# A change to a kernel

A Trainium2 kernel in raw Bass. Each change is traced through the code before it is run; then its result is given, and at the end why.

## The inputs

From the reference program:

~~~python
kernel_name = 'mk_dlrm_tower_d1_rec_r8_782db6'
~~~

The reference program's inputs, by name, type and shape:

~~~text
dense_ctx: float32 [2048, 16]
ids: int32 [2048, 32]
tbl_0: float32 [125000, 64]
tbl_1: float32 [1000, 64]
tbl_2: float32 [1000, 64]
tbl_3: float32 [1250, 64]
tbl_4: float32 [12500, 64]
tbl_5: float32 [1000, 64]
tbl_6: float32 [1250, 64]
tbl_7: float32 [12500, 64]
tbl_8: float32 [1250, 64]
tbl_9: float32 [1000, 64]
tbl_10: float32 [12500, 64]
tbl_11: float32 [1250, 64]
tbl_12: float32 [125000, 64]
tbl_13: float32 [125000, 64]
tbl_14: float32 [12500, 64]
tbl_15: float32 [12500, 64]
tbl_16: float32 [1000, 64]
tbl_17: float32 [12500, 64]
tbl_18: float32 [1000, 64]
tbl_19: float32 [1250, 64]
tbl_20: float32 [1000, 64]
tbl_21: float32 [12500, 64]
tbl_22: float32 [12500, 64]
tbl_23: float32 [1250, 64]
tbl_24: float32 [1000, 64]
tbl_25: float32 [1250, 64]
tbl_26: float32 [1000, 64]
tbl_27: float32 [1000, 64]
tbl_28: float32 [1000, 64]
tbl_29: float32 [1250, 64]
tbl_30: float32 [1000, 64]
tbl_31: float32 [1250, 64]
W_top1: float32 [544, 512]
b_top1: float32 [512]
W_top2: float32 [512, 256]
b_top2: float32 [256]
W_top3: float32 [256, 1]
L0_rec_kernels: float32 [496, 64, 64]
~~~

## The kernel

This version passes the check below.

~~~python
from contextlib import ExitStack
import concourse.bass as bass
from concourse import mybir
B, F, D = 2048, 32, 64
DENSE, H1, H2 = 16, 512, 256
HALVES = 2
HB = B // HALVES
NB = 512
CH = HB // NB
TILES = HB // 128
STAGES = F // 2
START = 1
P = 128
def pair_index(i, j):
    return i * F - i * (i + 1) // 2 + j - i - 1
def make_slots():
    slots = []
    for s in range(F):
        i = F - 1 - s
        slots.append((s, None))
        slots += [(s, m) for m in range(F // 2 - 1, (i + 1) // 2 - 1, -1)]
    return slots
SLOTS = make_slots()
NS = len(SLOTS)
UNITS = [(s, m) for s, m in SLOTS if m is not None]
NU = len(UNITS)
UNIT_OF = {}
SLOT_OF = []
for _k, (_s, _m) in enumerate(SLOTS):
    if _m is not None:
        UNIT_OF[_k] = len(SLOT_OF)
        SLOT_OF.append(_k)
FIRST = [SLOTS.index((s, None)) for s in range(F)]
UNITS_UPTO = [sum(1 for s, _ in UNITS if s <= t) for t in range(F)]
BLOCK = 32
BLOCKS = NS // BLOCK
ZROWS = 2 * NS
ZIN = ZROWS + DENSE
KC = (ZIN + P - 1) // P
KLAST = ZIN - (KC - 1) * P
KB = 4
KBATCH = NU // KB
KLEAD = 2
REDUCES = NS // 2
NEXT = HALVES - 1
assert HALVES == 2
AHEAD = 2
STAGE_AT = {FIRST[2 * a - 1 - (a >= 8) - (a >= 11)]: a for a in range(AHEAD, STAGES)}
assert len(STAGE_AT) == STAGES - AHEAD
NEXT_AT = {226: 0, 242: 1}
SPLIT_AT = [0] + [FIRST[s] + min(2, sum(1 for t, _ in UNITS if t == s)) for s in range(F - 1)]
def z_row(k, t):
    b, kk = divmod(k, BLOCK)
    return b * 2 * BLOCK + (kk % 2) * BLOCK + 2 * (kk // 2) + t
def dlrm_tower(nc, ids, tables, kmat, dense_t, w1, b1, w2, b2, w3, out):
    fp32, fp32r, i32 = mybir.dt.float32, mybir.dt.float32r, mybir.dt.int32
    ALU = mybir.AluOpType
    ACT = mybir.ActivationFunctionType
    z_dram = nc.dram_tensor("z_scratch", (ZROWS, B), fp32).ap()
    ctx = ExitStack()
    with ctx:
        def sb(name, shape, dt=fp32):
            return ctx.enter_context(nc.sbuf_tensor(name, shape, dt))
        def pb(name, shape, dt=fp32):
            return ctx.enter_context(nc.psum_tensor(name, shape, dt))
        def sem(name):
            return ctx.enter_context(nc.semaphore(name))
        x_t = sb("x_t", [P, HALVES, STAGES, HB])
        idx = sb("idx", [P, F * TILES], i32)
        gathered = sb("gathered", [P, 2, TILES, 2, D])
        x_dup = sb("x_dup", [P, 4, HB])
        x_split = sb("x_split", [P, 2, HB], fp32r)
        k_raw = sb("k_raw", [P, 2, KB * P])
        k_high = sb("k_high", [P, 4, KB * P], fp32r)
        k_low = sb("k_low", [P, 4, KB * P], fp32r)
        prod = sb("prod", [P, 4, HB])
        z_out = sb("z_out", [P, 2, NB])
        ident = sb("ident", [P, P])
        sel = sb("sel", [P, 2 * BLOCK - 2])
        b1_sb = sb("b1_sb", [P, H1 // P])
        b2_sb = sb("b2_sb", [P, H2 // P])
        w3_sb = sb("w3_sb", [P, H2 // P])
        room = x_t[:, 0, :, :].rearrange("p a b -> p (a b)")
        at = [0]
        def take(n):
            at[0] += n
            assert at[0] <= STAGES * HB
            return room[:, at[0] - n:at[0]]
        w1_sb = take(KC * H1).rearrange("p (k n) -> p k n", k=KC)
        w2_sb = take(H1 // P * H2).rearrange("p (k n) -> p k n", k=H1 // P)
        z_sb = take(2 * KC * NB).rearrange("p (r k n) -> p r k n", r=2, k=KC)
        h1_sb = take(2 * (H1 // P) * NB).rearrange("p (r k n) -> p r k n", r=2, k=H1 // P)
        h2_sb = take(2 * (H2 // P) * NB).rearrange("p (r k n) -> p r k n", r=2, k=H2 // P)
        y_sb = gathered[0:1, :, :, :, :].rearrange("p a t f d -> p (a t f d)")[:, 0:B]
        m_ps = pb("m_ps", [P, 2, HB])
        acc = pb("acc", [P, 2, NB])
        tr = pb("tr", [P, CH, NB])
        consts_ready = sem("consts_ready")
        zeroed = sem("zeroed")
        sel_zeroed = sem("sel_zeroed")
        idx_loaded = sem("idx_loaded")
        stage_gathered = [sem(f"stage_gathered{r}") for r in range(2)]
        transposed = sem("transposed")
        xt_ready = sem("xt_ready")
        dup_loaded = [sem(f"dup_loaded{r}") for r in range(4)]
        x_high_ready = sem("x_high_ready")
        x_ready = sem("x_ready")
        k_loaded = [sem(f"k_loaded{r}") for r in range(2)]
        k_high_ready = sem("k_high_ready")
        k_ready = sem("k_ready")
        unit_done = sem("unit_done")
        prod_ready = sem("prod_ready")
        reduced = sem("reduced")
        z_ready = sem("z_ready")
        z_stored = [sem(f"z_stored{r}") for r in range(2)]
        small_loaded = sem("small_loaded")
        pool_turn = sem("pool_turn")
        dup_started = sem("dup_started")
        store_started = sem("store_started")
        weights_loaded = sem("weights_loaded")
        z_loaded = [sem(f"z_loaded{r}") for r in range(2)]
        h1_ready = sem("h1_ready")
        h2_ready = sem("h2_ready")
        y_summed = sem("y_summed")
        y_ready = sem("y_ready")
        y_stored = sem("y_stored")
        STAGE_INCS = (STAGES // 2) * 2 * TILES * 16
        MLP = B // NB
        STORES = [len(range(r, BLOCKS, 2)) for r in range(2)]
        h1_summed = sem("h1_summed")
        h2_summed = sem("h2_summed")
        def h1_ps(c, n):
            return m_ps[:, n // 2, (n % 2) * NB:(n % 2 + 1) * NB]
        def h2_ps(c, n):
            return acc[:, n, :]
        def y_ps(c):
            return tr[0:1, c % 2, :]
        block = ctx.enter_context(nc.Block())
        @block.gpsimd
        def _(pool):
            nc.gpsimd.memset(ident[:], 0.0).then_inc(zeroed, 1)
            pool.wait_ge(zeroed, 1)
            nc.gpsimd.affine_select(out=ident[:], in_=ident[:], compare_op=ALU.not_equal, fill=1.0,
                                    base=0, pattern=[[-1, P]], channel_multiplier=1).then_inc(consts_ready, 1)
            def load_ids(h, after):
                for r in range(2) if after else ():
                    pool.wait_ge(stage_gathered[r], h * STAGE_INCS)
                    pool.sem_inc(pool_turn, 1)
                pool.dma_start(idx[:], ids[h, :, :]).then_inc(idx_loaded, 16)
                pool.wait_ge(idx_loaded, 16 * h + 16)
                pool.sem_inc(pool_turn, 1)
            def gather(h, a, first=False):
                if not first:
                    pool.wait_ge(transposed, (h * STAGES + a - 1) * CH + START)
                    pool.sem_inc(pool_turn, 1)
                for t in range(TILES):
                    for f in range(2):
                        field = 2 * (STAGES - 1 - a) + f
                        col = (2 * a + f) * TILES + t
                        nc.gpsimd.indirect_dma_start(
                            out=gathered[:, a % 2, t, f, :], out_offset=None, in_=tables[field],
                            in_offset=bass.IndirectOffsetOnAxis(ap=idx[:, col:col + 1], axis=0),
                        ).then_inc(stage_gathered[a % 2], 16)
            load_ids(0, False)
            for a in range(AHEAD):
                gather(0, a, first=True)
            with pool.Fori(0, HALVES) as h:
                for a in range(AHEAD, STAGES):
                    gather(h, a)
                with pool.If(h < HALVES - 1):
                    load_ids(NEXT, True)
                    for a in range(AHEAD):
                        gather(NEXT, a)
        @block.sync
        def _(sp):
            sp.dma_start(b1_sb[:], b1).then_inc(small_loaded, 16)
            sp.dma_start(b2_sb[:], b2).then_inc(small_loaded, 16)
            sp.dma_start(w3_sb[:], w3).then_inc(small_loaded, 16)
            with sp.Fori(0, HALVES) as h:
                def load_k(kb):
                    sp.wait_ge(k_ready, h * KBATCH + (kb - 1 if kb >= 2 else 0) + START)
                    for half in range(2):
                        sp.dma_start(k_raw[half * D:half * D + D, kb % 2, :],
                                     kmat[:, kb * KB * P:(kb + 1) * KB * P]).then_inc(k_loaded[kb % 2], 16)
                def dup_x(s):
                    i = F - 1 - s
                    sp.wait_ge(x_ready, h * F + (s - 3 if s >= 4 else 0) + START)
                    sp.sem_inc(dup_started, 1)
                    sp.wait_ge(reduced, h * REDUCES + (FIRST[s - 4] // 2 + 1 if s >= 4 else 0) + START)
                    sp.sem_inc(dup_started, 1)
                    sp.wait_ge(xt_ready, h * (CH * STAGES) + CH * (s // 2 + 1) + START)
                    sp.sem_inc(dup_started, 1)
                    lo = (i % 2) * D
                    for half in range(2):
                        sp.dma_start(x_dup[half * D:half * D + D, s % 4, :],
                                     x_t[lo:lo + D, h, s // 2, :]).then_inc(dup_loaded[s % 4], 16)
                def store_z(b):
                    sp.wait_ge(z_ready, h * BLOCKS + b + 1 + START)
                    sp.sem_inc(store_started, 1)
                    for g in range(4):
                        row = b * 2 * BLOCK + (g // 2) * BLOCK
                        sp.dma_start(z_dram[row:row + BLOCK, bass.ds(h * HB + (g % 2) * NB, NB)],
                                     z_out[g * BLOCK:(g + 1) * BLOCK, b % 2, :]).then_inc(z_stored[b % 2], 16)
                for kb in range(KLEAD):
                    load_k(kb)
                for s in range(2 * AHEAD):
                    dup_x(s)
                for k in range(NS):
                    if k in STAGE_AT:
                        dup_x(2 * STAGE_AT[k])
                        dup_x(2 * STAGE_AT[k] + 1)
                    u = UNIT_OF.get(k)
                    if u is not None and u % KB == 0 and u // KB + KLEAD < KBATCH:
                        load_k(u // KB + KLEAD)
                    if k % BLOCK == 8 and k > BLOCK:
                        store_z(k // BLOCK - 1)
                store_z(BLOCKS - 1)
            sp.wait_ge(prod_ready, NU + START)
            sp.dma_start(w1_sb[:, 0:KC - 1, :], w1[0:(KC - 1) * P, :].rearrange("(k p) n -> p k n", p=P)).then_inc(weights_loaded, 16)
            sp.dma_start(w1_sb[0:KLAST, KC - 1, :], w1[(KC - 1) * P:ZIN, :]).then_inc(weights_loaded, 16)
            sp.dma_start(w2_sb, w2.rearrange("(k p) n -> p k n", p=P)).then_inc(weights_loaded, 16)
            for c in range(MLP):
                if c >= 2:
                    sp.wait_ge(h1_summed, (c - 1) * (H1 // P))
                cols = slice(c * NB, (c + 1) * NB)
                if c % CH == 0:
                    h = c // CH
                    for r in range(2):
                        sp.wait_ge(z_stored[r], START + (h + 1) * STORES[r] * 64)
                sp.dma_start(z_sb[:, c % 2, 0:KC - 1, :],
                             z_dram[0:(KC - 1) * P, cols].rearrange("(k p) n -> p k n", p=P)).then_inc(z_loaded[c % 2], 16)
                sp.dma_start(z_sb[0:KLAST - DENSE, c % 2, KC - 1, :], z_dram[(KC - 1) * P:ZROWS, cols]).then_inc(z_loaded[c % 2], 16)
                sp.dma_start(z_sb[KLAST - DENSE:KLAST, c % 2, KC - 1, :], dense_t[:, cols]).then_inc(z_loaded[c % 2], 16)
            sp.wait_ge(y_ready, MLP)
            sp.dma_start(out, y_sb).then_inc(y_stored, 16)
            sp.wait_ge(y_stored, 16)
        @block.scalar
        def _(act):
            for s_ in (xt_ready, x_high_ready, k_high_ready, z_ready, z_stored[0], z_stored[1]):
                act.sem_inc(s_, START)
            def keep_xt(h, a):
                for c in range(CH):
                    act.wait_ge(transposed, (h * STAGES + a) * CH + c + 1 + START)
                    nc.scalar.activation(x_t[:, h, a, c * NB:(c + 1) * NB], tr[:, c, :], ACT.Copy).then_inc(xt_ready, 1)
            for a in range(AHEAD):
                keep_xt(0, a)
            with act.Fori(0, HALVES) as h:
                def split_k(kb):
                    act.wait_ge(k_loaded[kb % 2], h * (32 * KBATCH // 2) + 32 * (kb // 2 + 1))
                    act.wait_ge(unit_done, h * NU + (KB * (kb - 3) if kb >= 4 else 0) + START)
                    nc.scalar.activation(k_high[:, kb % 4, :], k_raw[:, kb % 2, :], ACT.Copy).then_inc(k_high_ready, 1)
                def split_x(s):
                    act.wait_ge(dup_loaded[s % 4], h * (32 * F // 4) + 32 * (s // 4 + 1))
                    act.wait_ge(unit_done, h * NU + (UNITS_UPTO[s - 2] if s >= 2 else 0) + START)
                    act.wait_ge(x_ready, h * F + (s - 1 if s >= 2 else 0) + START)
                    nc.scalar.activation(x_split[:, s % 2, :], x_dup[:, s % 4, :], ACT.Copy).then_inc(x_high_ready, 1)
                def keep_z(b):
                    act.wait_ge(reduced, h * REDUCES + (b + 1) * BLOCK // 2 + START)
                    act.wait_ge(z_stored[b % 2], h * (64 * STORES[b % 2]) + 64 * (b // 2) + START)
                    nc.scalar.activation(z_out[:, b % 2, :], acc[:, b % 2, :], ACT.Copy).then_inc(z_ready, 1)
                for kb in range(KLEAD):
                    split_k(kb)
                for k in range(NS):
                    if k in STAGE_AT:
                        keep_xt(h, STAGE_AT[k])
                    if k in NEXT_AT:
                        with act.If(h < HALVES - 1):
                            keep_xt(NEXT, NEXT_AT[k])
                    u = UNIT_OF.get(k)
                    if u is not None and u % KB == 0 and u // KB + KLEAD < KBATCH:
                        split_k(u // KB + KLEAD)
                    for s in range(F):
                        if SPLIT_AT[s] == k:
                            split_x(s)
                    if k % BLOCK == 4 and k > BLOCK:
                        keep_z(k // BLOCK - 1)
                keep_z(BLOCKS - 1)
            act.wait_ge(small_loaded, 48)
            def keep_h1(c):
                if c >= 2:
                    act.wait_ge(h2_summed, (c - 1) * (H2 // P))
                for n in range(H1 // P):
                    act.wait_ge(h1_summed, c * (H1 // P) + n + 1)
                    last = nc.scalar.activation(h1_sb[:, c % 2, n, :], h1_ps(c, n), ACT.Relu,
                                                bias=b1_sb[:, n:n + 1])
                    last.then_inc(h1_ready, 1)
            def keep_h2(c):
                if c >= 2:
                    act.wait_ge(y_summed, c - 1)
                for n in range(H2 // P):
                    act.wait_ge(h2_summed, c * (H2 // P) + n + 1)
                    nc.scalar.activation(h2_sb[:, c % 2, n, :], h2_ps(c, n), ACT.Relu,
                                         bias=b2_sb[:, n:n + 1]).then_inc(h2_ready, 1)
            keep_h1(0)
            for c in range(MLP):
                if c + 1 < MLP:
                    keep_h1(c + 1)
                keep_h2(c)
        @block.vector
        def _(dve):
            for s_ in (x_ready, k_ready, prod_ready):
                dve.sem_inc(s_, START)
            nc.vector.memset(sel[:], 0.0).then_inc(sel_zeroed, 1)
            dve.wait_ge(sel_zeroed, 1)
            nc.vector.memset(sel[0:D, BLOCK - 2:BLOCK - 1], 1.0).then_inc(consts_ready, 1)
            nc.vector.memset(sel[D:P, BLOCK - 1:BLOCK], 1.0).then_inc(consts_ready, 1)
            with dve.Fori(0, HALVES) as h:
                def split_k(kb):
                    dve.wait_ge(k_high_ready, h * KBATCH + kb + 1 + START)
                    nc.vector.tensor_tensor(k_low[:, kb % 4, :], k_raw[:, kb % 2, :],
                                            k_high[:, kb % 4, :].bitcast(fp32), ALU.subtract).then_inc(k_ready, 1)
                def split_x(s):
                    dve.wait_ge(x_high_ready, h * F + s + 1 + START)
                    nc.vector.tensor_tensor(x_split[D:P, s % 2, :], x_dup[D:P, s % 4, :],
                                            x_split[D:P, s % 2, :].bitcast(fp32), ALU.subtract).then_inc(x_ready, 1)
                for kb in range(KLEAD):
                    split_k(kb)
                for k in range(NS):
                    u = UNIT_OF.get(k)
                    if u is not None:
                        m = SLOTS[k][1]
                        dve.wait_ge(unit_done, h * NU + u + 1 + START)
                        dve.wait_ge(reduced, h * REDUCES + (SLOT_OF[u - 4] // 2 + 1 if u >= 4 else 0) + START)
                        nc.vector.tensor_tensor(prod[:, u % 4, :], m_ps[:, u % 2, :],
                                                x_t[:, h, STAGES - 1 - m, :], ALU.mult).then_inc(prod_ready, 1)
                        if u % KB == 0 and u // KB + KLEAD < KBATCH:
                            split_k(u // KB + KLEAD)
                    for s in range(F):
                        if SPLIT_AT[s] == k:
                            split_x(s)
            for c in range(MLP):
                dve.wait_ge(y_summed, c + 1)
                nc.vector.tensor_copy(y_sb[0:1, c * NB:(c + 1) * NB], y_ps(c)).then_inc(y_ready, 1)
        @block.tensor
        def _(pe):
            for s_ in (transposed, unit_done, reduced):
                pe.sem_inc(s_, START)
            pe.wait_ge(consts_ready, 3)
            def transpose(h, a, first=False):
                pe.wait_ge(stage_gathered[a % 2], h * STAGE_INCS + (a // 2 + 1) * 2 * TILES * 16)
                for c in range(CH):
                    if not first:
                        pe.wait_ge(xt_ready, (h * STAGES + a - 1) * CH + c + 1 + START)
                    for t in range(NB // P):
                        last = nc.tensor.transpose(
                            tr[:, c, t * P:(t + 1) * P],
                            gathered[:, a % 2, c * (NB // P) + t, :, :].rearrange("p f d -> p (f d)"), ident[:])
                    last.then_inc(transposed, 1)
            for a in range(AHEAD):
                transpose(0, a, first=(a == 0))
            with pe.Fori(0, HALVES) as h:
                def multiply(k):
                    u, s = UNIT_OF[k], SLOTS[k][0]
                    if u % KB == 0:
                        pe.wait_ge(k_ready, h * KBATCH + u // KB + 1 + START)
                    if u == 0 or SLOTS[SLOT_OF[u - 1]][0] != s:
                        pe.wait_ge(x_ready, h * F + s + 1 + START)
                    pe.wait_ge(prod_ready, h * NU + (u - 1 if u >= 2 else 0) + START)
                    cols = slice((u % KB) * P, (u % KB + 1) * P)
                    for part, k_part in enumerate((k_high, k_low)):
                        for c in range(CH):
                            last = nc.tensor.matmul(m_ps[:, u % 2, c * NB:(c + 1) * NB], k_part[:, u // KB % 4, cols],
                                                    x_split[:, s % 2, c * NB:(c + 1) * NB],
                                                    start=(part == 0), stop=(part == 1))
                    last.then_inc(unit_done, 1)
                def reduce(t):
                    b, q = divmod(t, BLOCK // 2)
                    if q == 0:
                        pe.wait_ge(z_ready, h * BLOCKS + (b - 1 if b >= 2 else 0) + START)
                    for k in (2 * t, 2 * t + 1):
                        s, m = SLOTS[k]
                        if m is None:
                            pe.wait_ge(dup_loaded[s % 4], h * (32 * F // 4) + 32 * (s // 4 + 1))
                            data = x_dup[:, s % 4, :]
                        else:
                            pe.wait_ge(prod_ready, h * NU + UNIT_OF[k] + 1 + START)
                            data = prod[:, UNIT_OF[k] % 4, :]
                        for c in range(CH):
                            g = (k % 2) * 2 + c
                            last = nc.tensor.matmul(acc[g * BLOCK:(g + 1) * BLOCK, b % 2, :],
                                                    sel[:, BLOCK - 2 - 2 * q:2 * BLOCK - 2 - 2 * q],
                                                    data[:, c * NB:(c + 1) * NB],
                                                    start=(q == 0), stop=(q == BLOCK // 2 - 1))
                    last.then_inc(reduced, 1)
                for k in range(NS):
                    if k in STAGE_AT:
                        transpose(h, STAGE_AT[k])
                    if k in NEXT_AT:
                        with pe.If(h < HALVES - 1):
                            transpose(NEXT, NEXT_AT[k])
                    if k in UNIT_OF:
                        multiply(k)
                    if k % 2 == 1 and k > 1:
                        reduce(k // 2 - 1)
                reduce(REDUCES - 1)
            pe.wait_ge(weights_loaded, 48)
            pe.wait_ge(small_loaded, 48)
            pe.wait_ge(prod_ready, HALVES * NU + START)
            pe.wait_ge(z_ready, HALVES * BLOCKS + START)
            pe.wait_ge(xt_ready, HALVES * CH * STAGES + START)
            def layer1(c):
                pe.wait_ge(z_loaded[c % 2], 48 * (c // 2 + 1))
                for n in range(H1 // P):
                    if c:
                        pe.wait_ge(h1_ready, (c - 1) * (H1 // P) + n + 1)
                    for kc in range(KC):
                        rows = P if kc < KC - 1 else KLAST
                        last = nc.tensor.matmul(h1_ps(c, n), w1_sb[0:rows, kc, n * P:(n + 1) * P],
                                                z_sb[0:rows, c % 2, kc, :], start=(kc == 0), stop=(kc == KC - 1))
                    last.then_inc(h1_summed, 1)
            def layer2(c):
                pe.wait_ge(h1_ready, (c + 1) * (H1 // P))
                for n in range(H2 // P):
                    if c:
                        pe.wait_ge(h2_ready, (c - 1) * (H2 // P) + n + 1)
                    for kc in range(H1 // P):
                        last = nc.tensor.matmul(h2_ps(c, n), w2_sb[:, kc, n * P:(n + 1) * P],
                                                h1_sb[:, c % 2, kc, :], start=(kc == 0), stop=(kc == H1 // P - 1))
                    last.then_inc(h2_summed, 1)
            def layer3(c):
                pe.wait_ge(h2_ready, (c + 1) * (H2 // P))
                if c >= 2:
                    pe.wait_ge(y_ready, c - 1)
                for kc in range(H2 // P):
                    last = nc.tensor.matmul(y_ps(c), w3_sb[:, kc:kc + 1], h2_sb[:, c % 2, kc, :],
                                            start=(kc == 0), stop=(kc == H2 // P - 1))
                last.then_inc(y_summed, 1)
            layer1(0)
            for c in range(MLP):
                if c + 1 < MLP:
                    layer1(c + 1)
                layer2(c)
                layer3(c)
def kernel(**inputs):
    import numpy as np
    import concourse.bacc as bacc
    from concourse.bass_utils import run_bass_kernel_spmd
    ids = np.asarray(inputs["ids"])
    k_in = np.asarray(inputs["L0_rec_kernels"])
    w1_in = np.asarray(inputs["W_top1"])
    ids_l = ids.reshape(HALVES, TILES, P, STAGES, 2)[:, :, :, ::-1, :].transpose(0, 2, 3, 4, 1)
    k_l = np.zeros((D, NU, 2, D), k_in.dtype)
    w1_l = np.zeros((ZIN, H1), w1_in.dtype)
    for k, (s, m) in enumerate(SLOTS):
        i = F - 1 - s
        if m is None:
            w1_l[z_row(k, 0)] = w1_in[i]
            continue
        for t in range(2):
            if 2 * m + t > i:
                p = pair_index(i, 2 * m + t)
                k_l[:, UNIT_OF[k], t, :] = k_in[p]
                w1_l[z_row(k, t)] = w1_in[F + p]
    w1_l[ZROWS:] = w1_in[w1_in.shape[0] - DENSE:]
    arrays = {
        "ids": np.ascontiguousarray(ids_l).reshape(HALVES, P, F * TILES),
        "kmat": k_l.reshape(D, NU * P),
        "dense_t": np.ascontiguousarray(np.asarray(inputs["dense_ctx"]).T),
        "w1": w1_l,
        "b1": np.ascontiguousarray(np.asarray(inputs["b_top1"]).reshape(H1 // P, P).T),
        "w2": np.ascontiguousarray(inputs["W_top2"]),
        "b2": np.ascontiguousarray(np.asarray(inputs["b_top2"]).reshape(H2 // P, P).T),
        "w3": np.ascontiguousarray(np.asarray(inputs["W_top3"]).reshape(H2 // P, P).T),
    }
    for f in range(F):
        arrays[f"tbl_{f}"] = np.ascontiguousarray(inputs[f"tbl_{f}"])
    nc = bacc.Bacc("TRN2", target_bir_lowering=False, num_devices=1)
    aps = {name: nc.dram_tensor(f"in_{name}", a.shape, mybir.dt.from_np(a.dtype), kind="ExternalInput").ap()
           for name, a in arrays.items()}
    out = nc.dram_tensor("out_y", (1, B), mybir.dt.float32, kind="ExternalOutput").ap()
    dlrm_tower(nc, aps["ids"], [aps[f"tbl_{f}"] for f in range(F)], aps["kmat"], aps["dense_t"],
               aps["w1"], aps["b1"], aps["w2"], aps["b2"], aps["w3"], out)
    r = run_bass_kernel_spmd(nc, [{f"in_{n}": a for n, a in arrays.items()}], core_ids=[0])
    return np.asarray(r.results[0]["out_y"]).reshape(B, 1)
~~~

## The check

Each version is built for the chip and then run in the instruction-level simulator with its race detector on. The run must end, and the outputs must be finite and agree with the reference within bounds. A version can fail by a data race, a semaphore race, a deadlock, NaN or inf, wrong values, a read of memory that it has not written, or a refusal by the build. The simulator fills memory that was never written with NaN and refuses most reads of bytes that still belong to an earlier tile.

## Change 1, to the kernel above

~~~diff
--- before.py
+++ after.py
@@ -10,6 +10,7 @@
 TILES = HB // 128
 STAGES = F // 2
 START = 1
+MR = 3
 P = 128
 def pair_index(i, j):
     return i * F - i * (i + 1) // 2 + j - i - 1
@@ -48,7 +49,6 @@
 STAGE_AT = {FIRST[2 * a - 1 - (a >= 8) - (a >= 11)]: a for a in range(AHEAD, STAGES)}
 assert len(STAGE_AT) == STAGES - AHEAD
 NEXT_AT = {226: 0, 242: 1}
-SPLIT_AT = [0] + [FIRST[s] + min(2, sum(1 for t, _ in UNITS if t == s)) for s in range(F - 1)]
 def z_row(k, t):
     b, kk = divmod(k, BLOCK)
     return b * 2 * BLOCK + (kk % 2) * BLOCK + 2 * (kk // 2) + t
@@ -68,8 +68,9 @@
         x_t = sb("x_t", [P, HALVES, STAGES, HB])
         idx = sb("idx", [P, F * TILES], i32)
         gathered = sb("gathered", [P, 2, TILES, 2, D])
-        x_dup = sb("x_dup", [P, 4, HB])
-        x_split = sb("x_split", [P, 2, HB], fp32r)
+        x_high = sb("x_high", [P, HB], fp32r)
+        x_low = sb("x_low", [P, HB], fp32r)
+        x_split = sb("x_split", [P, 4, HB], fp32r)
         k_raw = sb("k_raw", [P, 2, KB * P])
         k_high = sb("k_high", [P, 4, KB * P], fp32r)
         k_low = sb("k_low", [P, 4, KB * P], fp32r)
@@ -92,9 +93,9 @@
         h1_sb = take(2 * (H1 // P) * NB).rearrange("p (r k n) -> p r k n", r=2, k=H1 // P)
         h2_sb = take(2 * (H2 // P) * NB).rearrange("p (r k n) -> p r k n", r=2, k=H2 // P)
         y_sb = gathered[0:1, :, :, :, :].rearrange("p a t f d -> p (a t f d)")[:, 0:B]
-        m_ps = pb("m_ps", [P, 2, HB])
-        acc = pb("acc", [P, 2, NB])
-        tr = pb("tr", [P, CH, NB])
+        m_ps = pb("m_ps", [P, MR, HB])
+        acc = pb("acc", [P, NB])
+        tr = pb("tr", [P, NB])
         consts_ready = sem("consts_ready")
         zeroed = sem("zeroed")
         sel_zeroed = sem("sel_zeroed")
@@ -102,7 +103,7 @@
         stage_gathered = [sem(f"stage_gathered{r}") for r in range(2)]
         transposed = sem("transposed")
         xt_ready = sem("xt_ready")
-        dup_loaded = [sem(f"dup_loaded{r}") for r in range(4)]
+        split_loaded = [sem(f"split_loaded{r}") for r in range(4)]
         x_high_ready = sem("x_high_ready")
         x_ready = sem("x_ready")
         k_loaded = [sem(f"k_loaded{r}") for r in range(2)]
@@ -115,8 +116,7 @@
         z_stored = [sem(f"z_stored{r}") for r in range(2)]
         small_loaded = sem("small_loaded")
         pool_turn = sem("pool_turn")
-        dup_started = sem("dup_started")
-        store_started = sem("store_started")
+        sp_turn = sem("sp_turn")
         weights_loaded = sem("weights_loaded")
         z_loaded = [sem(f"z_loaded{r}") for r in range(2)]
         h1_ready = sem("h1_ready")
@@ -132,9 +132,9 @@
         def h1_ps(c, n):
             return m_ps[:, n // 2, (n % 2) * NB:(n % 2 + 1) * NB]
         def h2_ps(c, n):
-            return acc[:, n, :]
+            return m_ps[:, 2, n * NB:(n + 1) * NB]
         def y_ps(c):
-            return tr[0:1, c % 2, :]
+            return tr[0:1, :]
         block = ctx.enter_context(nc.Block())
         @block.gpsimd
         def _(pool):
@@ -182,21 +182,20 @@
                     for half in range(2):
                         sp.dma_start(k_raw[half * D:half * D + D, kb % 2, :],
                                      kmat[:, kb * KB * P:(kb + 1) * KB * P]).then_inc(k_loaded[kb % 2], 16)
-                def dup_x(s):
-                    i = F - 1 - s
-                    sp.wait_ge(x_ready, h * F + (s - 3 if s >= 4 else 0) + START)
-                    sp.sem_inc(dup_started, 1)
+                def stack_x(s):
+                    i, a = F - 1 - s, s // 2
+                    sp.wait_ge(unit_done, h * NU + (UNITS_UPTO[s - 4] if s >= 4 else 0) + START)
+                    sp.sem_inc(sp_turn, 1)
                     sp.wait_ge(reduced, h * REDUCES + (FIRST[s - 4] // 2 + 1 if s >= 4 else 0) + START)
-                    sp.sem_inc(dup_started, 1)
-                    sp.wait_ge(xt_ready, h * (CH * STAGES) + CH * (s // 2 + 1) + START)
-                    sp.sem_inc(dup_started, 1)
+                    sp.sem_inc(sp_turn, 1)
+                    sp.wait_ge(x_ready, h * STAGES + a + 1 + START)
+                    sp.sem_inc(sp_turn, 1)
                     lo = (i % 2) * D
-                    for half in range(2):
-                        sp.dma_start(x_dup[half * D:half * D + D, s % 4, :],
-                                     x_t[lo:lo + D, h, s // 2, :]).then_inc(dup_loaded[s % 4], 16)
+                    sp.dma_start(x_split[0:D, s % 4, :].bitcast(fp32), x_high[lo:lo + D, :].bitcast(fp32)).then_inc(split_loaded[s % 4], 16)
+                    sp.dma_start(x_split[D:P, s % 4, :].bitcast(fp32), x_low[lo:lo + D, :].bitcast(fp32)).then_inc(split_loaded[s % 4], 16)
                 def store_z(b):
                     sp.wait_ge(z_ready, h * BLOCKS + b + 1 + START)
-                    sp.sem_inc(store_started, 1)
+                    sp.sem_inc(sp_turn, 1)
                     for g in range(4):
                         row = b * 2 * BLOCK + (g // 2) * BLOCK
                         sp.dma_start(z_dram[row:row + BLOCK, bass.ds(h * HB + (g % 2) * NB, NB)],
@@ -204,15 +203,15 @@
                 for kb in range(KLEAD):
                     load_k(kb)
                 for s in range(2 * AHEAD):
-                    dup_x(s)
+                    stack_x(s)
                 for k in range(NS):
                     if k in STAGE_AT:
-                        dup_x(2 * STAGE_AT[k])
-                        dup_x(2 * STAGE_AT[k] + 1)
+                        stack_x(2 * STAGE_AT[k])
+                        stack_x(2 * STAGE_AT[k] + 1)
                     u = UNIT_OF.get(k)
                     if u is not None and u % KB == 0 and u // KB + KLEAD < KBATCH:
                         load_k(u // KB + KLEAD)
-                    if k % BLOCK == 8 and k > BLOCK:
+                    if k % BLOCK == 6 and k > BLOCK:
                         store_z(k // BLOCK - 1)
                 store_z(BLOCKS - 1)
             sp.wait_ge(prod_ready, NU + START)
@@ -236,12 +235,13 @@
             sp.wait_ge(y_stored, 16)
         @block.scalar
         def _(act):
-            for s_ in (xt_ready, x_high_ready, k_high_ready, z_ready, z_stored[0], z_stored[1]):
+            for s_ in (xt_ready, x_high_ready, k_high_ready, z_ready, z_stored[0], z_stored[1],
+                       *split_loaded):
                 act.sem_inc(s_, START)
             def keep_xt(h, a):
                 for c in range(CH):
                     act.wait_ge(transposed, (h * STAGES + a) * CH + c + 1 + START)
-                    nc.scalar.activation(x_t[:, h, a, c * NB:(c + 1) * NB], tr[:, c, :], ACT.Copy).then_inc(xt_ready, 1)
+                    nc.scalar.activation(x_t[:, h, a, c * NB:(c + 1) * NB], tr[:], ACT.Copy).then_inc(xt_ready, 1)
             for a in range(AHEAD):
                 keep_xt(0, a)
             with act.Fori(0, HALVES) as h:
@@ -249,30 +249,30 @@
                     act.wait_ge(k_loaded[kb % 2], h * (32 * KBATCH // 2) + 32 * (kb // 2 + 1))
                     act.wait_ge(unit_done, h * NU + (KB * (kb - 3) if kb >= 4 else 0) + START)
                     nc.scalar.activation(k_high[:, kb % 4, :], k_raw[:, kb % 2, :], ACT.Copy).then_inc(k_high_ready, 1)
-                def split_x(s):
-                    act.wait_ge(dup_loaded[s % 4], h * (32 * F // 4) + 32 * (s // 4 + 1))
-                    act.wait_ge(unit_done, h * NU + (UNITS_UPTO[s - 2] if s >= 2 else 0) + START)
-                    act.wait_ge(x_ready, h * F + (s - 1 if s >= 2 else 0) + START)
-                    nc.scalar.activation(x_split[:, s % 2, :], x_dup[:, s % 4, :], ACT.Copy).then_inc(x_high_ready, 1)
+                def split_x(a):
+                    for s in (2 * a - 2, 2 * a - 1):
+                        act.wait_ge(split_loaded[s % 4], h * (32 * F // 4) + (32 * (s // 4 + 1) if a else 0) + START)
+                    act.wait_ge(xt_ready, (h * STAGES + a + 1) * CH + START)
+                    nc.scalar.activation(x_high[:], x_t[:, h, a, :], ACT.Copy).then_inc(x_high_ready, 1)
                 def keep_z(b):
                     act.wait_ge(reduced, h * REDUCES + (b + 1) * BLOCK // 2 + START)
                     act.wait_ge(z_stored[b % 2], h * (64 * STORES[b % 2]) + 64 * (b // 2) + START)
-                    nc.scalar.activation(z_out[:, b % 2, :], acc[:, b % 2, :], ACT.Copy).then_inc(z_ready, 1)
+                    nc.scalar.activation(z_out[:, b % 2, :], acc[:], ACT.Copy).then_inc(z_ready, 1)
+                split_x(0)
                 for kb in range(KLEAD):
                     split_k(kb)
+                split_x(1)
                 for k in range(NS):
                     if k in STAGE_AT:
                         keep_xt(h, STAGE_AT[k])
+                        split_x(STAGE_AT[k])
                     if k in NEXT_AT:
                         with act.If(h < HALVES - 1):
                             keep_xt(NEXT, NEXT_AT[k])
                     u = UNIT_OF.get(k)
                     if u is not None and u % KB == 0 and u // KB + KLEAD < KBATCH:
                         split_k(u // KB + KLEAD)
-                    for s in range(F):
-                        if SPLIT_AT[s] == k:
-                            split_x(s)
-                    if k % BLOCK == 4 and k > BLOCK:
+                    if k % BLOCK == 3 and k > BLOCK:
                         keep_z(k // BLOCK - 1)
                 keep_z(BLOCKS - 1)
             act.wait_ge(small_loaded, 48)
@@ -309,25 +309,26 @@
                     dve.wait_ge(k_high_ready, h * KBATCH + kb + 1 + START)
                     nc.vector.tensor_tensor(k_low[:, kb % 4, :], k_raw[:, kb % 2, :],
                                             k_high[:, kb % 4, :].bitcast(fp32), ALU.subtract).then_inc(k_ready, 1)
-                def split_x(s):
-                    dve.wait_ge(x_high_ready, h * F + s + 1 + START)
-                    nc.vector.tensor_tensor(x_split[D:P, s % 2, :], x_dup[D:P, s % 4, :],
-                                            x_split[D:P, s % 2, :].bitcast(fp32), ALU.subtract).then_inc(x_ready, 1)
+                def split_x(a):
+                    dve.wait_ge(x_high_ready, h * STAGES + a + 1 + START)
+                    nc.vector.tensor_tensor(x_low[:], x_t[:, h, a, :],
+                                            x_high[:].bitcast(fp32), ALU.subtract).then_inc(x_ready, 1)
+                split_x(0)
                 for kb in range(KLEAD):
                     split_k(kb)
+                split_x(1)
                 for k in range(NS):
                     u = UNIT_OF.get(k)
                     if u is not None:
                         m = SLOTS[k][1]
                         dve.wait_ge(unit_done, h * NU + u + 1 + START)
                         dve.wait_ge(reduced, h * REDUCES + (SLOT_OF[u - 4] // 2 + 1 if u >= 4 else 0) + START)
-                        nc.vector.tensor_tensor(prod[:, u % 4, :], m_ps[:, u % 2, :],
+                        nc.vector.tensor_tensor(prod[:, u % 4, :], m_ps[:, u % MR, :],
                                                 x_t[:, h, STAGES - 1 - m, :], ALU.mult).then_inc(prod_ready, 1)
                         if u % KB == 0 and u // KB + KLEAD < KBATCH:
                             split_k(u // KB + KLEAD)
-                    for s in range(F):
-                        if SPLIT_AT[s] == k:
-                            split_x(s)
+                    if k in STAGE_AT:
+                        split_x(STAGE_AT[k])
             for c in range(MLP):
                 dve.wait_ge(y_summed, c + 1)
                 nc.vector.tensor_copy(y_sb[0:1, c * NB:(c + 1) * NB], y_ps(c)).then_inc(y_ready, 1)
@@ -339,11 +340,11 @@
             def transpose(h, a, first=False):
                 pe.wait_ge(stage_gathered[a % 2], h * STAGE_INCS + (a // 2 + 1) * 2 * TILES * 16)
                 for c in range(CH):
-                    if not first:
-                        pe.wait_ge(xt_ready, (h * STAGES + a - 1) * CH + c + 1 + START)
+                    if not (first and c == 0):
+                        pe.wait_ge(xt_ready, (h * STAGES + a) * CH + c + START)
                     for t in range(NB // P):
                         last = nc.tensor.transpose(
-                            tr[:, c, t * P:(t + 1) * P],
+                            tr[:, t * P:(t + 1) * P],
                             gathered[:, a % 2, c * (NB // P) + t, :, :].rearrange("p f d -> p (f d)"), ident[:])
                     last.then_inc(transposed, 1)
             for a in range(AHEAD):
@@ -354,30 +355,30 @@
                     if u % KB == 0:
                         pe.wait_ge(k_ready, h * KBATCH + u // KB + 1 + START)
                     if u == 0 or SLOTS[SLOT_OF[u - 1]][0] != s:
-                        pe.wait_ge(x_ready, h * F + s + 1 + START)
-                    pe.wait_ge(prod_ready, h * NU + (u - 1 if u >= 2 else 0) + START)
+                        pe.wait_ge(split_loaded[s % 4], h * (32 * F // 4) + 32 * (s // 4 + 1) + START)
+                    pe.wait_ge(prod_ready, h * NU + (u - MR + 1 if u >= MR else 0) + START)
                     cols = slice((u % KB) * P, (u % KB + 1) * P)
                     for part, k_part in enumerate((k_high, k_low)):
                         for c in range(CH):
-                            last = nc.tensor.matmul(m_ps[:, u % 2, c * NB:(c + 1) * NB], k_part[:, u // KB % 4, cols],
-                                                    x_split[:, s % 2, c * NB:(c + 1) * NB],
+                            last = nc.tensor.matmul(m_ps[:, u % MR, c * NB:(c + 1) * NB], k_part[:, u // KB % 4, cols],
+                                                    x_split[:, s % 4, c * NB:(c + 1) * NB],
                                                     start=(part == 0), stop=(part == 1))
                     last.then_inc(unit_done, 1)
                 def reduce(t):
                     b, q = divmod(t, BLOCK // 2)
                     if q == 0:
-                        pe.wait_ge(z_ready, h * BLOCKS + (b - 1 if b >= 2 else 0) + START)
+                        pe.wait_ge(z_ready, h * BLOCKS + b + START)
                     for k in (2 * t, 2 * t + 1):
                         s, m = SLOTS[k]
                         if m is None:
-                            pe.wait_ge(dup_loaded[s % 4], h * (32 * F // 4) + 32 * (s // 4 + 1))
-                            data = x_dup[:, s % 4, :]
+                            pe.wait_ge(split_loaded[s % 4], h * (32 * F // 4) + 32 * (s // 4 + 1) + START)
+                            data = x_split[:, s % 4, :].bitcast(fp32)
                         else:
                             pe.wait_ge(prod_ready, h * NU + UNIT_OF[k] + 1 + START)
                             data = prod[:, UNIT_OF[k] % 4, :]
                         for c in range(CH):
                             g = (k % 2) * 2 + c
-                            last = nc.tensor.matmul(acc[g * BLOCK:(g + 1) * BLOCK, b % 2, :],
+                            last = nc.tensor.matmul(acc[g * BLOCK:(g + 1) * BLOCK, :],
                                                     sel[:, BLOCK - 2 - 2 * q:2 * BLOCK - 2 - 2 * q],
                                                     data[:, c * NB:(c + 1) * NB],
                                                     start=(q == 0), stop=(q == BLOCK // 2 - 1))
@@ -419,8 +420,8 @@
                     last.then_inc(h2_summed, 1)
             def layer3(c):
                 pe.wait_ge(h2_ready, (c + 1) * (H2 // P))
-                if c >= 2:
-                    pe.wait_ge(y_ready, c - 1)
+                if c >= 1:
+                    pe.wait_ge(y_ready, c)
                 for kc in range(H2 // P):
                     last = nc.tensor.matmul(y_ps(c), w3_sb[:, kc:kc + 1], h2_sb[:, c % 2, kc, :],
                                             start=(kc == 0), stop=(kc == H2 // P - 1))
@@ -444,7 +445,7 @@
     for k, (s, m) in enumerate(SLOTS):
         i = F - 1 - s
         if m is None:
-            w1_l[z_row(k, 0)] = w1_in[i]
+            w1_l[z_row(k, 0)] = w1_l[z_row(k, 1)] = w1_in[i]
             continue
         for t in range(2):
             if 2 * m + t > i:
~~~

### Trace

1. Hunks in order.
 - `MR = 3` is added and `SPLIT_AT` is removed.
 - `x_dup` goes; `x_high` and `x_low` (one slot each) appear, and `x_split` grows to four slots.
 - PSUM: `m_ps` has three slots, `acc` and `tr` one bank each.
 - `split_loaded` replaces `dup_loaded`; `sp_turn` replaces two semaphores.
 - `h2_ps` moves to `m_ps[:, 2]`, and `y_ps` to the single `tr` bank.
 - SP: `stack_x` replaces `dup_x`, with a new `unit_done` wait; `store_z` moves from 8 to 6 mod 32.
 - ACT: `split_loaded` gets START, `keep_xt` uses the single `tr`, `split_x` works per stage, and `keep_z` moves to 3.
 - DVE: `split_x` per stage, `m_ps` index `u % MR`.
 - PE: transpose, multiply, reduce and layer3 waits are changed.
 - Host: both `w1_l` rows of a None slot take `w1_in[i]`.

2. Space. SBUF: `x_dup` 16 KiB plus `x_split` 8 KiB become 4 + 4 + 16 KiB, so there is no growth. PSUM: `m_ps` is 3 × 1024 × 4 B = 12 KiB, six banks; `acc` and `tr` add one each, which makes exactly eight.

3. Arithmetic. Are the None rows still right? `x_split[0:D]` holds the high part and `x_split[D:P]` the low part. `sel` sends the halves to two z rows, and both rows now carry `w1_in[i]`, so high plus low gives the full sum. For s = 2a, i is odd and `lo` = 64, the f = 1 field of stage a. The fields match.

4. Operands. The DMA views both sides as fp32 with `.bitcast(fp32)`, so it makes no dtype cast on the SP queue. The source bytes were rounded by the fp32r writes of ACT and DVE.

5. Reuse of `x_high` and `x_low`. Can ACT overwrite a stage still being copied? `split_x(a)` waits on `split_loaded` for s = 2a-2 and 2a-1, the only copies of stage a-1. The full 32 counts have then landed, and those DMAs followed `x_ready`, so the DVE read is over too. For a = 0, h = 1, the indices -2 % 4 = 2 and -1 % 4 = 3 name s = 30, 31 at 256 + START. That closes it.

6. Single `tr` and `acc`. Chunk N of the transposes waits for `xt_ready` ≥ N + START, so all earlier copies are out. `reduce` with q = 0 waits for `z_ready` ≥ h*9 + b + START, so block b-1 has been copied out. Both rings of one are guarded.

7. Slot numbers, for the order of waits. Row s has (s+1)//2 units: s=1 has 1, s=2 has 1, s=3 has 2, and so on; NU = 256, NS = 288, KBATCH = 64. `UNITS_UPTO[18]` = 2(1+…+9) = 90 and `UNITS_UPTO[19]` = 100. `FIRST` begins 0, 1, 3, 5, 8, 11.

8. First trips. SP issues `load_k(0)`, `load_k(1)`, then `stack_x(0..3)`. `stack_x(0)` needs `x_ready` of stage 0: ACT's `split_x(0)` comes first and DVE's follows. ACT's `split_x(1)` needs s = 0, 1, which SP issues without needing stage 1. At k = 5 (a = 2), `stack_x(4)` wants `unit_done` 0 + START and `reduced` 1 + START; `reduce(0)` runs at k = 3. `stack_x(5)` wants one unit, done at k = 2. The start moves.

9. Middle trips. For a < 8 the stage sits at `FIRST[2a-1]`, and `stack_x(2a+1)` wants the units up to row 2a-3, all before that slot. For a = 8, 9, 10 it sits at `FIRST[2a-2]`; for a = 10 that is `FIRST[18]`, and `stack_x(21)` wants `UNITS_UPTO[17]` = 81, again all earlier units. SP has by then issued `load_k` for u = 80, batch 22. No later SP line is needed to finish those units.

10. At a = 11 the formula subtracts two: `STAGE_AT` has `FIRST[2*11-1-1-1]` = `FIRST[19]`. There SP runs `stack_x(22)` and then `stack_x(23)`, whose first line is `sp.wait_ge(unit_done, h * NU + (UNITS_UPTO[s - 4] if s >= 4 else 0) + START)`. With s = 23 and h = 0 it wants all units through row 19: 100 + START. Row 19's units are u = 90 to 99, and their slots come after `FIRST[19]`. Can they finish while SP stands here?

11. What SP has issued so far: `load_k(u // KB + KLEAD)` for u = 0, 4, …, 88, so the last is batch 24, units 96 to 99. PE's own weights through 99 are present. That alone would just suffice, so the DVE queue has to be followed.

12. DVE at u = 92 writes the product, then meets `if u % KB == 0 ...: split_k(u // KB + KLEAD)`, that is `split_k(25)`. It waits for `k_high_ready` ≥ 26 + START. That comes from ACT's `split_k(25)` at the same slot, which waits for `k_loaded[1]` ≥ 32·13. Only `load_k(25)` supplies it, and SP issues that at u = 92, behind `stack_x(23)`.

13. So DVE stops after the products of units 0 to 92. PE's `pe.wait_ge(prod_ready, h * NU + (u - MR + 1 if u >= MR else 0) + START)` lets u = 95 through (it wants 93) and holds u = 96 (it wants 94). PE's interleaved `reduce` may stop it sooner, never later. `unit_done` reaches at most 96 + START, short of 100 + START.

14. The cycle: SP waits for PE's unit 99, PE for DVE's product 93, DVE for ACT's `split_k(25)`, and ACT for SP's `load_k(25)`. Could the ring of three in `m_ps` or the lead of two batches break it? The lead covers PE's weights but not the DVE split sitting in the queue at u = 92. Had DVE got by, a = 12 would stop as well: `stack_x(25)` wants 121 units while the last batch issued is 29, units to 119.

15. The old `dup_x` had no such wait. Its `x_ready` line wanted only the split of row s-4, placed at most two units into a row by `SPLIT_AT`. The added full-row `unit_done` wait is what reaches past the SP position.

16. Remaining places. layer3 waits for `y_ready` ≥ c before rewriting the one `tr` bank, and layer2 writes `m_ps` slot 2 after `prod_ready` for all units. Neither is reached.

17. Weighing: the buffers and values hold up, but the queue order in half 0 at stage 11 closes a cycle on every schedule, with no data race met before it. The forecast is a hang.

Verdict before the run: it deadlocks (chance of passing: 3 in 100).

### Result

The version deadlocked.

~~~text
DeadlockException: Deadlock detected!
simulate(): machine quiescent with 14 timeline(s) still parked — deadlock:
  Core 0: PE waits for DVE, DVE waits for ACT, ACT waits for SP, SP waits for PE.
  The program has branches, so an instruction said to be still to come may never run.
  Core 0: PE is stuck at I-6407 (Matmult, kernel.py:381): prod_ready (Sem119) is 94 and must be >= 95. DVE I-3090 (TensorTensor, kernel.py:326) adds 1 on each pass of its loop, and DVE is stuck in that loop at I-3852; 255 more instructions would add to it.
  Core 0: DVE is stuck at I-3852 (TensorTensor, kernel.py:310): k_high_ready (Sem116) is 26 and must be >= 27. ACT I-2094 (Activation, kernel.py:251) adds 1 on each pass of its loop, and ACT is stuck in that loop at I-2582; 63 more instructions would add to it.
  Core 0: ACT is stuck at I-2582 (RegisterAlu, just before kernel.py:251): k_loaded1 (Sem115) is 384 and must be >= 416. SP I-1078 (DMACopy, kernel.py:183) adds 16 on each pass of its loop, and SP is stuck in that loop at I-1562; 63 more instructions would add to it.
  Core 0: SP is stuck at I-1562 (EventSemaphore, just after kernel.py:195): unit_done (Sem118) is 97 and must be >= 101. PE I-5094 (Matmult, kernel.py:363) adds 1 on each pass of its loop, and PE is stuck in that loop at I-6407
~~~

## Trying a fix

Steps 10 to 14 already found this cycle. `unit_done` 97 against 101 is `stack_x(23)`; `prod_ready` 94 against 95 is unit 96; `k_high_ready` 26 against 27 and `k_loaded1` 384 against 416 are batch 25. The `(a >= 11)` term of `STAGE_AT` must go, since the new wait covers whole rows.

~~~diff
--- before.py
+++ after.py
@@ -47,5 +47,5 @@
 assert HALVES == 2
 AHEAD = 2
-STAGE_AT = {FIRST[2 * a - 1 - (a >= 8) - (a >= 11)]: a for a in range(AHEAD, STAGES)}
+STAGE_AT = {FIRST[2 * a - 1 - (a >= 8)]: a for a in range(AHEAD, STAGES)}
 assert len(STAGE_AT) == STAGES - AHEAD
 NEXT_AT = {226: 0, 242: 1}
~~~

Stages 11 to 15 now stand at `FIRST[2a-2]`, slots 120, 143, 168, 195 and 224. There `stack_x(2a+1)` wants only rows through 2a-3, whose units and weight loads all lie earlier. Stage 15 still precedes `NEXT_AT` slot 226. At slot 195 the transpose comes before the `z_ready` wait, and `keep_xt` before `keep_z`, so no new cycle arises. The remaining risk is a race or a wrong value in code not reached before. Chance of passing: 88 in 100.

The patched version passed the check.

One reading above is corrected by the message: `prod_ready` 94 against 95 is not unit 96's wait but that of a reduce, since line 381 is the `acc` matmul; both want the product of unit 93, so the cycle is the same. The run confirms that one changed index cures the hang and that no race or wrong value was hidden behind it; the patched version was not run on a chip. The single edit also moves stages 12 to 15, where the same slip stood. The patch gives up one row of lead in the transposes, splits and copies of stages 11 to 15. The one-slot PSUM rings and the four-slot `x_split` stay.

## Why change 1 failed

The deciding rule comes from the code: each engine's program stops at its wait, so a wait on SP may ask only for work that needs no later line of SP. Before the change, `dup_x` asked for the split of row s - 4, which `SPLIT_AT` places two units into the row before it for these stages, for the reduction that reads slot `FIRST[s - 4]`, and for the stage's own `xt_ready` counts, so the earlier slots of stages 11 to 15 were safe.

A chip would hang too: the Trainium skill on debugging hangs lists an unsatisfiable set of semaphore waits as a cause (not run).

The trace in hindsight. The forecast of a hang was right, and by the reported cause; steps 10 to 14 decided it. The result also settles what step 13 left open: a reduce did stop PE before u = 96. Line 381 is the `acc` matmul of `reduce(56)`, reached at k = 115, which wants the product of unit 93. The further stop at stage 12 was not run; the patched version lacks it, since `stack_x(25)` moves with its stage to `FIRST[22]`, after all 121 units that it wants.

To carry over. When a wait on a queue that also issues loads is widened or moved earlier, compare the last unit it demands with the last load already issued there, including loads other engines' queues need to reach that unit.
